# A change to a kernel

A Trainium2 kernel in raw Bass. Each change is traced through the code before it is run; then its result is given, and at the end why.

## The inputs

From the reference program:

~~~python
kernel_name = 'mk_gnn_resnorm_d4_gnn_r8_68a773'
~~~

The reference program's inputs, by name, type and shape:

~~~text
x: float32 [6250, 128]
src: int32 [106250]
dst: int32 [106250]
edge_type_8: int32 [106250]
edge_weight: float32 [106250]
L0_gnn_coef1: float32 [8, 4]
L0_gnn_bases1: float32 [4, 128, 128]
L0_gnn_loopw1: float32 [128, 128]
L0_gnn_bias1: float32 [128]
L0_gnn_coef2: float32 [8, 4]
L0_gnn_bases2: float32 [4, 128, 128]
L0_gnn_loopw2: float32 [128, 128]
L0_gnn_bias2: float32 [128]
L0_gnn_coef3: float32 [8, 4]
L0_gnn_bases3: float32 [4, 128, 128]
L0_gnn_loopw3: float32 [128, 128]
L0_gnn_bias3: float32 [128]
L1_gnn_W: float32 [128, 256]
L1_gnn_b: float32 [128]
L2_gnn_w1: float32 [8, 128, 128]
L2_gnn_sl1: float32 [128, 128]
L2_gnn_b1: float32 [128]
L2_gnn_w2: float32 [8, 128, 128]
L2_gnn_sl2: float32 [128, 128]
L2_gnn_b2: float32 [128]
L3_gnn_W: float32 [128, 256]
L3_gnn_b: float32 [128]
~~~

## The kernel

This version passes the check below. Parts that the changes do not touch are left out, as marked.

~~~python
import concourse.bass as bass
from concourse import mybir
from contextlib import ExitStack
F32 = mybir.dt.float32
BF16 = mybir.dt.bfloat16
I32 = mybir.dt.int32
ALU = mybir.AluOpType
ACT = mybir.ActivationFunctionType
AX = mybir.AxisListType
DVE = mybir.EngineType.DVE
SP = mybir.EngineType.SP
D = 128
# ... lines 13 to 16 left out
WIN = 16
KEYS = WIN * N_RELS
HALF = 8
RING = 2 * HALF
BLOCKS = 8
BLOCK = 104
TILES = BLOCKS * BLOCK
TURNS = TILES // RING
# ... lines 25 to 29 left out
NP = CHUNKS * CHUNK
# ... lines 31 to 33 left out
PARTS = 3
# ... lines 35 to 37 left out
BUCKET = 64
BUCKETS = NP // BUCKET
# ... lines 40 to 47 left out
MAX_SWEEPS = BUCKETS
BLOCK_EDGES = HALF * D
BLOCKS_OF = NP // D
# ... lines 51 to 54 left out
LAYERS = [
    dict(kind=REL, src="x", lin=0, add=("x",), norm=False),
    dict(kind=REL, src="h", lin=1, add=("h",), norm=False),
    dict(kind=REL, src="h", lin=2, add=("h", "x"), norm=True),
    dict(kind=MEAN, mean=0, weighted=True, norm=True),
    dict(kind=REL, src="x", lin=3, add=(), norm=False),
    dict(kind=REL, src="h", lin=4, add=("x",), norm=True),
# ... lines 62 to 74 left out
def edge_passes(eng, P, more, before, turn, opened=None, moved=None):
# ... lines 76 to 83 left out
def edge_chunks(nc, eng, P, more, before, turn, round_end, step, last, lag):
# ... lines 85 to 99 left out
    for c in range(CHUNKS, last):
# ... lines 101 to 110 left out
def sum_chunks(nc, eng, left, turn, group_end, step, last):
# ... lines 112 to 123 left out
    for c in range(CHUNKS, last):
# ... lines 125 to 133 left out
def build(nc, x, x_cols, src, src_cols, dst, etype, weight_cols, coefs, bases, loops, rel_ws, mean_ws, biases, mean_biases, out):
    with ExitStack() as ctx:
# ... lines 136 to 139 left out
        def sem(name):
            return ctx.enter_context(nc.semaphore(name))
# ... lines 142 to 177 left out
        iota = sb("iota", [128, THRESHOLDS + BUCKETS])
# ... lines 179 to 182 left out
        zero = sb("zero", [128, 2 * BLOCKS_OF])
# ... lines 184 to 209 left out
        bucket_of = edges_i[0:BUCKETS, 0:2, 0:BLOCK_EDGES // 2]
        bucket_hot = ring[0:BUCKETS, RING * D:RING * D + BLOCK_EDGES]
        ranked = ring[0:BUCKETS, RING * D + BLOCK_EDGES:RING * D + 2 * BLOCK_EDGES]
        run = sb("run", [D, BLOCK_EDGES])
        before = run[:, 0:HALF * BUCKETS].rearrange("p (s b) -> p s b", b=BUCKETS)
        starts_of = sb("starts_of", [D, RING])
        total = sb("total", [D, BUCKETS])
        below = sb("below", [D, BUCKETS])
# ... lines 218 to 225 left out
        near_off = edges_i[0:WIN, 0:2, :]
        low_lane, high_lane = sb("low_lane", [D, 1]), sb("high_lane", [D, 1])
        share = sb("share", [D, 2, BLOCKS_OF])
        offT2 = wgtT
        dst2_i = pos_i
        past = work[0:BUCKETS, 0:2 * GROUPS].rearrange("p (n g) -> p n g", n=2)
        group_low = sb("group_low", [D, GROUPS])
        group_span = sb("group_span", [1, GROUPS])
        span2 = sb("span2", [1, 2])
        span2_i = sb("span2_i", [1, 2], I32)
        sweeps_i = sb("sweeps_i", [1, 2], I32)
        first_groups = sb("first_groups", [1, GROUPS], I32)
        groups_at = sb("groups_at", [1, GROUPS], I32)
        group_begun = work[0:CHUNKS, 2 * GROUPS:3 * GROUPS]
        chunk_col = sb("chunk_col", [CHUNKS, 2])
        chunk_i = sb("chunk_i", [1, CHUNKS], I32)
        group_end = sb("group_end", [1, CHUNKS + 1], I32)
        y = sb("y", [D, 2, CHUNK])
        rows = sb("rows", [D, 4, SUB, D])
        win_rows = rows_in[0:WIN, :, :]
        nearT = [y[0:WIN, :, :].rearrange("p b n -> p (b n)"), rows[0:WIN, 0:2, :, :].rearrange("p a s d -> p (a s d)")]
        dstT = rows[:, 2:4, :, :].rearrange("p a s d -> p (a s d)")[:, 0:TILES]
        stats = sb("stats", [128, 4, SUB, 6])
        mv = sb("mv", [128, 4, SUB, 2])
        std = sb("std", [128, 4, SUB])
        rstd = sb("rstd", [128, 4, SUB])
        SUM = [bank("sum0"), bank("sum1")]
        MSG = [bank("msg0"), bank("msg1")]
        LIN = [bank("lin0"), bank("lin1")]
        IOTA = bank("iota_ps")
        AGG = bank("agg")
# ... lines 257 to 262 stand in the diff
        weights_in, late_weights_in = sem("weights_in"), sem("late_weights_in")
        dve_step = sem("dve_step")
        src_cast, key_set, low_set = sem("src_cast"), sem("key_set"), sem("low_set")
        turned_in = sem("turned_in")
        tables_set = sem("tables_set")
        row_read = sem("row_read")
        passes_set = sem("passes_set")
        gathered = [sem(f"gathered{s}") for s in range(RING)]
        lent_in, lent_landed, lent_placed = sem("lent_in"), sem("lent_landed"), sem("lent_placed")
        onehot_ready = [sem(f"onehot_ready{q}") for q in range(4)]
        summed = [sem(f"summed{q}") for q in range(4)]
        evacuated = [sem(f"evacuated{q}") for q in range(4)]
        messaged = [sem(f"messaged{h}") for h in range(2)]
        added = sem("added")
        pass_moved = sem("pass_moved")
        waits_passed = sem("waits_passed")
        window_set = sem("window_set")
        win_in = [sem(f"win_in{q}") for q in range(4)]
# ... lines 281 to 287 stand in the diff
        off_in = [sem(f"off_in{h}") for h in range(2)]
        near_ready = [sem(f"near_ready{h}") for h in range(2)]
        expanded = [sem(f"expanded{q}") for q in range(4)]
        lanes_set = sem("lanes_set")
        hot_ready = [sem(f"hot_ready{h}") for h in range(2)]
        counted = [sem(f"counted{h}") for h in range(2)]
        counts_closed, share_set = sem("counts_closed"), sem("share_set")
        group_step, groups_reset = sem("group_step"), sem("groups_reset")
        blocks_set = [sem(f"blocks_set{h}") for h in range(2)]
        flats_step, settle_step = sem("flats_step"), sem("settle_step")
        scaled = [sem(f"scaled{q}") for q in range(4)]
        tagged = [sem(f"tagged{q}") for q in range(4)]
        scattered = [sem(f"scattered{q}") for q in range(4)]
        pass_opened = sem("pass_opened")
        all_scattered = sem("all_scattered")
        past_set, past_in, chunk_found, chunk_turned, groups_set = (
            sem("past_set"), sem("past_in"), sem("chunk_found"), sem("chunk_turned"), sem("groups_set"))
        group_landed = [sem(f"group_landed{g}") for g in range(DEEP)]
        tags_read = sem("tags_read")
        group_hot = sem("group_hot")
        grouped = sem("grouped")
        group_added = sem("group_added")
        sweep_moved = sem("sweep_moved")
        own_turned, own_kept = sem("own_turned"), sem("own_kept")
        agg_ready, combined = sem("agg_ready"), sem("combined")
        round_ends_found, chunk_rounds_found, round_ends_in, round_ends_set = (
            sem("round_ends_found"), sem("chunk_rounds_found"), sem("round_ends_in"), sem("round_ends_set"))
        folded = sem("folded")
        acc_lin, acc_set = sem("acc_lin"), sem("acc_set")
        part = sem("part")
        y_ready, y_kept = sem("y_ready"), sem("y_kept")
# ... lines 319 to 335 left out
        def apart(eng):
            eng.sem_inc(waits_passed, 1)
# ... lines 338 to 348 left out
        def _(sp):
# ... lines 350 to 358 left out
            def lend(l, n, p, between=None):
# ... lines 360 to 363 left out
                for part_of in range(QUAD):
                    if between:
                        between(n, part_of)
                    if part_of == 0:
# ... lines 368 to 371 left out
                    for first in range(D // QUAD * part_of, D // QUAD * (part_of + 1), 8):
# ... lines 373 to 401 left out
            for l in range(2):
# ... lines 403 to 406 left out
                def buckets(n, part_of):
                    i = sp.snap(n * QUAD + (l * TURNS + part_of))
# ... lines 409 to 463 left out
        def _(pool):
# ... lines 465 to 473 left out
            nc.gpsimd.iota(iota[:, THRESHOLDS:THRESHOLDS + BUCKETS], [[BUCKET, BUCKETS]], base=BUCKET, channel_multiplier=0,
# ... lines 475 to 489 left out
            nc.gpsimd.memset(zero[:, :], 0.0).then_inc(lanes_set, 1)
# ... lines 491 to 495 left out
            for l, layer in enumerate(LAYERS):
                r, m = REL_BEFORE[l], MEAN_BEFORE[l]
                if layer["kind"] == MEAN:
                    if m == 0:
# ... lines 500 to 503 left out
                        with pool.Fori(0, P) as p:
# ... lines 505 to 518 left out
                            pool.sem_inc(all_scattered, 1)
                        pool.wait_ge(groups_set, 1)
                        sweeps = pool.value_load(sweeps_i[0:1, 0:1], min_val=1, max_val=MAX_SWEEPS)
                        with pool.Fori(0, sweeps) as p:
                            n = pool.snap(p * ROUNDS)
                            for i in range(ROUNDS):
                                for g in range(DEEP):
                                    G = DEEP * i + g
                                    four = slice(GROUP * G, GROUP * G + GROUP)
# ... lines 528 to 554 left out
                with pool.Fori(0, P) as p:
                    pool.sem_inc(pass_opened, 1)
# ... lines 557 to 575 left out
        def _(act):
            act.sem_inc(evacuated[2], 1)
            act.sem_inc(evacuated[3], 1)
            act.sem_inc(own_kept, 2)
            act.sem_inc(pos_kept, 1)
            act.sem_inc(acc_set, 2)
            act.sem_inc(x_kept, 2)
            for j in range(2):
                act.sem_inc(rows_dma[j], 16)
# ... lines 585 to 598 left out
            act.activation(coef[:, :, :, :].rearrange("p n r b -> p (n r b)"), AGG[:, 0:3 * N_RELS * N_BASES],
# ... lines 600 to 617 left out
            for l, layer in enumerate(LAYERS):
                rel = layer["kind"] == REL
                r = REL_BEFORE[l]
                if rel:
                    chunk_loop(act, lambda c, j, n: start_acc(layer, c, j))
                    def keep_pos(i):
                        act.wait_ge(pos_summed, i + (r * TURNS + 2))
                        act.activation(posT[:, bass.ds(i * HALF + r * (TURNS * HALF), HALF)], AGG[:, 0:HALF], ACT.Copy)\
                           .then_inc(pos_kept, 1)
# ... lines 627 to 638 left out
                else:
# ... lines 640 to 651 left out
                    def weigh_blocks(h, k, i):
                        act.wait_ge(blocks_set[h], k + 1)
                        for t in range(HALF):
                            e = i * RING + HALF * h + t
                            last = act.activation(block_hot[:, h, t, 1, :], block_hot[:, h, t, 0, :], ACT.Copy,
                                                  scale=wgtT[:, e:e + 1])
                        last.then_inc(hot_ready[h], 1)
# ... lines 659 to 689 left out
                def norm_step(c, j, n, end):
                    if is_chunk(c - 2):
                        deviate(c - 2, j)
                    if is_chunk(c - 3):
                        store(act, l, c - 3, 1 - j)
                        if not last_layer:
                            keep_x(n_norm, c - 3, AGG)
# ... lines 697 to 703 left out
        def _(pe):
            for q in (1, 3):
                pe.sem_inc(summed[q], 1)
            pe.sem_inc(lent_placed, 1)
            for h in range(2):
                pe.sem_inc(messaged[h], 1)
            for q in range(4):
                pe.sem_inc(expanded[q], 1)
            for h in range(2):
                pe.sem_inc(counted[h], 1)
            pe.sem_inc(pos_summed, 1)
            pe.sem_inc(grouped, DEEP)
            pe.sem_inc(turned, 2)
            pe.sem_inc(back_turned, 4)
            pe.wait_ge(consts_set, 8)
            def turn_table(tile, banks):
                for b in range(2):
                    for c in range(4):
                        last = nc.tensor.transpose(banks[b][:, c * BLOCK:(c + 1) * BLOCK], tile[:, 4 * b + c, :],
                                                   ident[0:BLOCK, 0:BLOCK])
                    last.then_inc(turned_in, 1)
# ... lines 725 to 736 left out
            nc.tensor.matmul(AGG[:, 0:3 * N_RELS * N_BASES], ones[0:1, :], coef_row[:, :],
                             start=True, stop=True).then_inc(turned_in, 1)
            def back(layer, c, j):
# ... lines 740 to 742 left out
                for s in range(blocks_of(c)):
                    last = nc.tensor.transpose(AGG[:, s * D:(s + 1) * D], rows[:, j, s, :], ident[:, :])
                last.then_inc(back_turned, 1)
# ... lines 746 to 753 left out
            nc.tensor.matmul(AGG[0:CHUNKS, 0:BLOCK], begun_last[:, :], ident[0:BLOCK, 0:BLOCK],
                             start=True, stop=True).then_inc(round_ends_in, 1)
            pe.wait_ge(chunk_rounds_found, 1)
            nc.tensor.matmul(AGG[0:1, 0:CHUNKS], chunk_round[:, :], ident[0:CHUNKS, 0:CHUNKS],
# ... lines 758 to 761 left out
            for l, layer in enumerate(LAYERS):
                rel = layer["kind"] == REL
                r = REL_BEFORE[l]
                if rel:
                    if l == 2:
                        pe.wait_ge(totals_set, 1)
                        pe.wait_ge(pos_kept, 2 * TURNS + 1)
                        nc.tensor.matmul(AGG[:, 0:BUCKETS], ones[0:BUCKETS, :], total[0:BUCKETS, :],
                                         start=True, stop=True).then_inc(totals_in, 1)
                    if l == 0:
                        for n, (first, end) in enumerate(X_LOADS):
                            pe.wait_ge(x_in[n], 16)
                            for c in range(first, end):
                                own(layer, c, c)
                        pe.wait_ge(tables_set, 5)
                    else:
                        pe.wait_ge(rows_ready, 4 + CHUNKS * l)
                        if layer["src"] == "x":
                            pe.wait_ge(x_kept, 2 + CHUNKS * NORM_BEFORE[l])
                        else:
                            pe.wait_ge(y_kept, CHUNKS * KEPT_BEFORE[l])
                        chunk_loop(pe, lambda c, j, n: own(layer, c, j))
                    if layer["lin"] < 3:
                        W = mix_w
                        pe.wait_ge(part, layer["lin"] + 1)
                    else:
                        W = rel_w[:, layer["lin"] - 3, :, :]
                    if l == 2:
                        pe.wait_ge(past_set, 1)
                        nc.tensor.matmul(AGG[:, 0:2 * GROUPS], ones[0:BUCKETS, :], past.rearrange("p n g -> p (n g)"),
                                         start=True, stop=True).then_inc(past_in, 1)
                        pe.wait_ge(chunk_found, 1)
                        nc.tensor.matmul(AGG[0:1, 0:CHUNKS], chunk_col[:, 1:2], ident[0:CHUNKS, 0:CHUNKS],
                                         start=True, stop=True).then_inc(chunk_turned, 1)
                    def opened(p):
# ... lines 797 to 803 stand in the diff
                                                    start=True, stop=True)
                        last.then_inc(pos_summed, 1)
                    def messages_ranking(i, k):
                        messages(i, k)
                        sum_pos(i)
                    def messages(i, k):
                        gathers_there = pe.snap((i * 3 + 2) // QUAD * 16 + (gathers(RING - 1) * r + 16))
                        lent_there = pe.snap((k + 1) // QUAD * 16 + 1)
                        for h in range(2):
                            for q in (2 * h, 2 * h + 1):
                                pe.wait_ge(onehot_ready[q], k + 1)
                                pe.wait_ge(evacuated[(q + 2) % 4], k + 1)
                                for t in range(4):
                                    if 4 * q + t < RING - 1:
                                        pe.wait_ge(gathered[4 * q + t], i * 16 + (GATHER_PASS * r + 16))
                                    else:
                                        pe.wait_ge(gathered[4 * q + t], gathers_there)
                                        pe.wait_ge(lent_placed, lent_there)
                                    last = nc.tensor.matmul(SUM[q % 2][:, t * KEYS:(t + 1) * KEYS], rows_in[:, 4 * q + t, :],
                                                            onehot[:, 4 * q + t, :], start=True, stop=True)
                                last.then_inc(summed[q], 1)
                            for q in (2 * h, 2 * h + 1):
                                pe.wait_ge(evacuated[q], k + 1 + h)
                            pe.wait_ge(added, k * RING + HALF * h + HALF)
                            for n in range(N_RELS):
                                last = nc.tensor.matmul(MSG[h][:, 0:HALF * WIN], W[:, n, :],
                                                        sums[:, h, n, :, :].rearrange("p t v -> p (t v)"),
                                                        start=(n == 0), stop=(n == N_RELS - 1))
                            last.then_inc(messaged[h], 1)
                else:
                    pe.wait_ge(x_kept, 2 + CHUNKS * NORM_BEFORE[l])
                    m = MEAN_BEFORE[l]
                    def own_rows(c, n):
# ... lines 837 to 842 left out
                        for s in range(SUB):
                            at = c * CHUNK + s * D
                            last = nc.tensor.matmul(rows_of[:, s * D:(s + 1) * D], xT[:, at:at + D], mean_wT[:, m, 0, :],
                                                    start=False, stop=(s == SUB - 1))
                        last.then_inc(own_turned, 1)
                    def expand(i, k):
                        for h in range(2):
                            for q in (2 * h, 2 * h + 1):
# ... lines 851 to 853 left out
                                for t in range(4):
                                    e = (4 * (q % 2) + t) * D
                                    last = nc.tensor.matmul(MSG[q % 2][:, t * D:(t + 1) * D], nearT[h][:, e:e + D],
                                                            win_rows[:, 4 * q + t, :], start=True, stop=True)
                                last.then_inc(expanded[q], 1)
                        for h in range(2):
                            pe.wait_ge(hot_ready[h], k + 1)
                            for t in range(HALF):
                                last = nc.tensor.matmul(COUNTED[:, 0:2 * BLOCKS_OF], onehot[:, HALF * h + t, :],
                                                        block_hot[:, h, t, :, :].rearrange("p w b -> p (w b)"),
                                                        start=False, stop=False)
                            last.then_inc(counted[h], 1)
                    pe.wait_ge(folded, 3)
                    if m == 0:
                        pe.wait_ge(rows_ready, 4 + CHUNKS * l)
                        nc.tensor.matmul(COUNTED[:, 0:2 * BLOCKS_OF], ident[:, :], zero[:, :], start=True, stop=False)
# ... lines 870 to 875 left out
                        nc.tensor.matmul(COUNTED[:, 0:2 * BLOCKS_OF], ident[:, :], zero[:, :],
# ... lines 877 to 884 left out
                    def add_up(i, n):
                        x0 = pe.snap(sweeps * (m * GROUPS) + n * DEEP)
                        for g in range(DEEP):
# ... lines 888 to 895 left out
                            for t in range(GROUP):
                                row = group_in[:, g, t, 0:D] if m == 0 else gather_in[:, g, t, :]
                                last = nc.tensor.matmul(MSG[b][:, at * D:(at + 1) * D], row, hots[b][:, at, t, :],
                                                        start=(t == 0), stop=(t == GROUP - 1))
                            last.then_inc(grouped, 1)
                def mix_sums(c, j):
# ... lines 902 to 904 left out
                    for s in range(blocks_of(c)):
                        at = c * CHUNK + s * D
                        last = nc.tensor.matmul(LIN[j][:, s * D:(s + 1) * D], acc[:, at:at + D], mean_wT[:, m, 1, :],
                                                start=True, stop=True)
                    last.then_inc(turned, 1)
                def turn(c, j):
                    pe.wait_ge(y_ready, c + (r * CHUNKS + 1))
                    pe.wait_ge(rows_ready, c + (l * CHUNKS + 3))
                    for s in range(blocks_of(c)):
                        last = nc.tensor.transpose(LIN[j][:, s * D:(s + 1) * D], y[:, j, s * D:(s + 1) * D], ident[:, :])
                    last.then_inc(turned, 1)
                def rel_step(c, j, n, end):
                    if is_chunk(c - 1):
                        turn(c - 1, 1 - j)
                    if layer["norm"] and is_chunk(c - 3):
                        back(layer, c - 3, 1 - j)
                def mean_step(c, j, end):
                    if is_chunk(c - 1):
                        mix_sums(c - 1, 1 - j)
                    if l < len(LAYERS) - 1 and is_chunk(c - 3):
                        back(layer, c - 3, 1 - j)
                if rel:
                    edge_passes(pe, P, more, r, messages, opened)
                    if l == 1:
                        pe.wait_ge(pos_kept, TURNS + 1)
                        pe.wait_ge(lows_set, 1)
                        for b in range(2):
                            if b:
                                pe.wait_ge(lows_read, b)
                            nc.tensor.matmul(AGG[:, 0:4 * BLOCK], ones[0:BLOCK, :], lows[:, b * 4 * BLOCK:(b + 1) * 4 * BLOCK],
                                             start=True, stop=True).then_inc(lows_in, 1)
                        pe.wait_ge(lows_read, 2)
                    opened(more)
                    edge_chunks(nc, pe, P, more, r, messages_ranking if r < 2 else messages, round_end, rel_step,
                                CHUNKS + 3 if layer["norm"] else CHUNKS + 1, LAG if layer["norm"] else SHORT_LAG)
                else:
                    sum_sweeps(pe, left, add_up)
                    sum_chunks(nc, pe, left, add_up, group_end, mean_step, CHUNKS + 3)
        @block.vector
        def _(dve):
            steps_done = [0]
            def link(ins):
                steps_done[0] += 1
                ins.then_inc(dve_step, 1)
# ... lines 949 to 954 stand in the diff
                dve.sem_inc(near_ready[h], 1)
                dve.sem_inc(bucket_used[h], 1)
            dve.sem_inc(group_added, DEEP)
            dve.sem_inc(all_scattered, 1)
            flat = "p c e -> p (c e)"
            dve.wait_ge(dst_in, 16)
            link(nc.vector.tensor_copy(dst_f[:, :, :], dst_i[:, :, :]))
            link(nc.vector.tensor_reduce(low[:, :], dst_f[:, :, :], AX.X, ALU.min))
            link(nc.vector.scalar_tensor_tensor(type_f[:, :, :].rearrange(flat), dst_f[:, :, :].rearrange(flat), FAR,
                                                dst_f[:, :, :].rearrange(flat), ALU.is_lt, ALU.mult))
            link(nc.vector.tensor_reduce(high[:, :], type_f[:, :, :], AX.X, ALU.max))
            link(nc.vector.tensor_tensor(high[:, :], high[:, :], low[:, :], ALU.subtract))
            link(nc.vector.tensor_reduce(span[:, :], high[:, :], AX.X, ALU.max))
            nc.vector.tensor_scalar(low[:, :], low[:, :], float(NP - WIN), None, ALU.min).then_inc(low_set, 1)
            dve.wait_ge(low_set, 1)
            for c in range(BLOCKS):
                ins = nc.vector.tensor_scalar(dst_f[:, c, :], dst_f[:, c, :], low[:, c:c + 1], None, ALU.subtract)
            link(ins)
            dve.wait_ge(turned_in, 1)
            link(nc.vector.tensor_reduce(span_row[:, 0:1], LIN[0][0:1, 0:BLOCK], AX.X, ALU.max))
            for n, more in enumerate((WIN, 0)):
                ins = nc.vector.tensor_scalar(span_i[:, n:n + 1], span_row[:, 0:1], float(more), None, ALU.add)
            link(ins)
            for b in range(2):
                ins = nc.vector.tensor_copy(first_window[:, b * 4 * BLOCK:(b + 1) * 4 * BLOCK], MSG[b][0:1, 0:4 * BLOCK])
            ins.then_inc(row_read, 1)
            nc.vector.tensor_scalar(passes[:, :], span_i[:, :], WIN.bit_length() - 1, None,
                                    ALU.logical_shift_right).then_inc(passes_set, 1)
            dve.wait_ge(type_in, 16)
            link(nc.vector.tensor_copy(type_f[:, :, :], type_i[:, :, :]))
            nc.vector.scalar_tensor_tensor(type_f[:, :, :].rearrange(flat), dst_f[:, :, :].rearrange(flat), float(N_RELS),
                                           type_f[:, :, :].rearrange(flat), ALU.mult, ALU.add).then_inc(key_set, 1)
            dve.wait_ge(consts_set, 11)
            link(nc.vector.tensor_scalar(tile_i[:, :], tile_i[:, :], RING.bit_length() - 1, None, ALU.logical_shift_right))
            link(nc.vector.tensor_scalar(tile_round[:, :], tile_i[:, :], 1.0, None, ALU.add))
            each = [BLOCK, CHUNKS, BLOCKS]
            link(nc.vector.tensor_tensor(begun[:, :, :], low[:, :].unsqueeze(1).broadcast_to(each),
                                         chunk_end[:, :].unsqueeze(2).broadcast_to(each), ALU.is_lt))
            link(nc.vector.tensor_tensor(begun[:, :, :], begun[:, :, :], tile_round[:, :].unsqueeze(1).broadcast_to(each),
                                         ALU.mult))
            nc.vector.tensor_reduce(begun_last[:, :], begun[:, :, :], AX.X, ALU.max).then_inc(round_ends_found, 1)
            dve.wait_ge(round_ends_in, 1)
            nc.vector.tensor_reduce(chunk_round[:, :], AGG[0:CHUNKS, 0:BLOCK], AX.X, ALU.max).then_inc(chunk_rounds_found, 1)
            dve.wait_ge(round_ends_in, 2)
            nc.vector.tensor_copy(round_end[:, 1:CHUNKS + 1], AGG[0:1, 0:CHUNKS]).then_inc(round_ends_set, 1)
            dve.wait_ge(round_ends_set, 1)
            dve.wait_ge(passes_set, 1)
            dve.wait_ge(row_read, 1)
            dve.wait_ge(src_cast, 1)
            dve.wait_ge(lanes_set, 6)
            P = dve.value_load(passes[0:1, 0:1], min_val=1, max_val=MAX_PASSES)
            more = dve.value_load(passes[0:1, 1:2], min_val=0, max_val=MAX_PASSES - 1)
            for l, layer in enumerate(LAYERS):
                rel = layer["kind"] == REL
                r, m = REL_BEFORE[l], MEAN_BEFORE[l]
                if rel and layer["lin"] < 3:
                    n = layer["lin"]
# ... lines 1012 to 1018 stand in the diff
                        for e in range(N_RELS):
                            by = coef[:, n, e, b:b + 1]
                            if b == 0:
                                ins = nc.vector.tensor_scalar(mix_w[:, e, :], basis[:, n, b, :], by, None, ALU.mult)
                            else:
                                ins = nc.vector.scalar_tensor_tensor(mix_w[:, e, :], basis[:, n, b, :], by, mix_w[:, e, :],
                                                                     ALU.mult, ALU.add)
                        if b < N_BASES - 1:
                            link(ins)
                    ins.then_inc(part, 1)
                if layer["kind"] == MEAN and m == 0:
                    nc.vector.tensor_copy(window[:, :], first_window[:, :]).then_inc(window_set, 1)
                link(nc.vector.tensor_copy(IOTA[:, 0:THRESHOLDS + BUCKETS], iota[:, :]))
                if rel:
                    link(nc.vector.tensor_copy(window[:, :], first_window[:, :]))
                if l == 1:
                    dve.wait_ge(late_weights_in, 48)
                    for n in range(2):
                        ins = nc.vector.tensor_tensor(mean_wT[:, n, 0, :], mean_wT[:, n, 0, :], ident[:, :], ALU.add)
                    ins.then_inc(folded, 1)
                    nc.vector.tensor_copy(ones_bf[:, :], ones[0:PARTS, 0:D]).then_inc(folded, 1)
                    for n in range(PARTS):
                        link(nc.vector.tensor_copy(bias_part[:, :], mean_bias[:, :]))
                        link(nc.vector.tensor_copy(bias_part_f[:, n, :], bias_part[:, :]))
                        link(nc.vector.tensor_tensor(mean_bias[:, :], mean_bias[:, :], bias_part_f[:, n, :], ALU.subtract))
                    link(nc.vector.tensor_scalar(mean_bias[:, :], bias_part_f[:, 0, :], ident[0:PARTS, 0:1], None, ALU.mult))
                    for n in range(1, PARTS):
                        ins = nc.vector.scalar_tensor_tensor(mean_bias[:, :], bias_part_f[:, n, :], ident[0:PARTS, n:n + 1],
                                                             mean_bias[:, :], ALU.mult, ALU.add)
                        link(ins)
                    nc.vector.tensor_copy(bias_parts[:, :], mean_bias[:, :]).then_inc(folded, 1)
                if l == 2:
                    dve.wait_ge(totals_in, 1)
                    link(nc.vector.tensor_copy(below[:, :], AGG[:, 0:BUCKETS]))
                    link(nc.vector.scalar_tensor_tensor(before[:, 0, :], IOTA[:, NATURAL:NATURAL + BUCKETS], lane[:, 0:1],
                                                        below[:, :], ALU.is_le, ALU.mult, accum_out=upto[:, 0:1]))
                    for n in range(2):
                        nc.vector.tensor_scalar(past[:, n, :], edge_of[0:BUCKETS, :], float(n * (GROUP * D - 1)),
                                                upto[0:BUCKETS, 0:1], ALU.add, ALU.is_ge).then_inc(group_step, 1)
                    dve.wait_ge(group_step, 2)
                    dve.sem_inc(past_set, 1)
                    dve.wait_ge(past_in, 1)
                    link(nc.vector.tensor_scalar(group_low[:, :], AGG[:, 0:GROUPS], float(BUCKET), None, ALU.mult))
                    link(nc.vector.tensor_scalar(group_begun, group_low[0:CHUNKS, :], chunk_col[:, 0:1], None, ALU.is_lt))
                    link(nc.vector.tensor_reduce(chunk_col[:, 1:2], group_begun, AX.X, ALU.add))
                    link(nc.vector.scalar_tensor_tensor(group_span[:, :], AGG[0:1, GROUPS:2 * GROUPS], float(BUCKET),
                                                        group_low[0:1, :], ALU.mult, ALU.subtract))
                    dve.sem_inc(chunk_found, 1)
                    link(nc.vector.tensor_reduce(span2[:, 0:1], group_span[:, :], AX.X, ALU.max))
                    for n, more_nodes in enumerate((SPAN, 0)):
                        ins = nc.vector.tensor_scalar(span2_i[:, n:n + 1], span2[:, 0:1], float(more_nodes), None, ALU.add)
                    link(ins)
# ... lines 1071 to 1073 left out
                    link(nc.vector.tensor_scalar(chunk_i[:, :], AGG[0:1, 0:CHUNKS], float(DEEP - 1), None, ALU.add))
                    nc.vector.tensor_scalar(group_end[:, 1:CHUNKS + 1], chunk_i[:, :], DEEP.bit_length() - 1, None,
                                            ALU.logical_shift_right).then_inc(groups_set, 1)
                    dve.wait_ge(pos_kept, 2 * TURNS + 1)
                def onehots(h, i, k):
                    dve.wait_ge(summed[2 * h + 1], k + 1)
                    each = [D, 4, KEYS]
                    for q in (2 * h, 2 * h + 1):
                        nc.vector.tensor_tensor(onehot[:, 4 * q:4 * q + 4, :], IOTA[:, 0:KEYS].unsqueeze(1).broadcast_to(each),
                                                keyT[:, bass.ds(i * RING + 4 * q, 4)].unsqueeze(2).broadcast_to(each),
                                                ALU.is_equal).then_inc(onehot_ready[q], 1)
                def adds(h, i, k):
                    _, starts = nc.values_load_multi_w_load_instructions(
                        window[0:1, bass.ds(i * RING + HALF * h, HALF)], engines=[DVE], min_val=0, max_val=NP - WIN,
                        skip_runtime_bounds_check_because="starts are destinations, held to NP - WIN on the chip")
                    dve.wait_ge(messaged[h], k + 2)
                    for s in range(HALF):
                        dve.wait_ge(added, k * RING + (RING + HALF * h + s))
                        at = bass.ds(starts[s], WIN)
                        nc.vector.tensor_tensor(acc[:, at], MSG[h][:, s * WIN:(s + 1) * WIN], acc[:, at],
                                                ALU.add).then_inc(added, 1)
                def flats():
                    nc.vector.tensor_copy(off_i, dst_f).then_inc(flats_set, 1)
                    dve.wait_ge(tables_set, 4)
                    nc.vector.tensor_scalar(pad[:, :], offT[:, PADS:TILES], FAR / 2, None, ALU.is_ge).then_inc(flats_step, 1)
                    nc.vector.tensor_scalar(pad_bucket[:, :], dst_f[:, BLOCKS - 1, :], FAR / 2, float(PAD_BUCKET),
                                            ALU.is_ge, ALU.mult).then_inc(flats_step, 1)
                    dve.wait_ge(src_flat_in, 16)
                    nc.vector.tensor_scalar(bucket_i, bucket_i, BUCKET.bit_length() - 1, None,
                                            ALU.logical_shift_right).then_inc(flats_step, 1)
                    dve.wait_ge(flats_step, 3)
                    nc.vector.scalar_tensor_tensor(offT[:, PADS:TILES], pad[:, :], 0.5, offT[:, PADS:TILES],
                                                   ALU.is_lt, ALU.mult).then_inc(flats_step, 1)
                    nc.vector.scalar_tensor_tensor(srcT[:, PADS:TILES], pad[:, :], float(PAD_BUCKET * BUCKET), srcT[:, PADS:TILES],
# ... lines 1108 to 1114 stand in the diff
                def rank(i):
                    n = dve.snap(i + r * TURNS)
                    half = BLOCK_EDGES // 2
                    for h in range(2):
                        dve.wait_ge(bucket_in[h], n * 16 + 16)
# ... lines 1120 to 1138 stand in the diff
                        if t >= HALF:
                            dve.wait_ge(settle_step, done + (t - HALF + 1))
                        nc.vector.scalar_tensor_tensor(before[:, t % HALF, :], IOTA[:, THRESHOLDS:THRESHOLDS + BUCKETS],
                                                       srcT[:, bass.ds(i * RING + t, 1)], below[:, :], ALU.is_le, ALU.mult,
                                                       accum_out=starts_of[:, t:t + 1]).then_inc(settle_step, 1)
                    dve.wait_ge(settle_step, done + RING)
                    at = bass.ds(i * RING, RING)
                    nc.vector.scalar_tensor_tensor(posT[:, at], starts_of[:, :], -1.0, posT[:, at],
                                                   ALU.add, ALU.add).then_inc(settle_step, 1)
                    dve.wait_ge(settle_step, done + (RING + 1))
                def destinations():
                    for c in range(BLOCKS):
                        ins = nc.vector.tensor_scalar(lows[:, c * BLOCK:(c + 1) * BLOCK], ident[0:BLOCK, 0:BLOCK],
                                                      low[:, c:c + 1], None, ALU.mult)
                    ins.then_inc(lows_set, 1)
                    for b in range(2):
                        part_of = slice(b * 4 * BLOCK, (b + 1) * 4 * BLOCK)
                        dve.wait_ge(lows_in, b + 1)
                        nc.vector.tensor_tensor(dstT[:, part_of], offT[:, part_of], AGG[:, 0:4 * BLOCK], ALU.add).then_inc(lows_read, 1)
                    dve.wait_ge(lows_read, 2)
                    link(nc.vector.tensor_scalar(dstT, dstT, float(N_NODES - 1), None, ALU.min))
                def locate(i, k):
                    at = bass.ds(i * RING, RING)
                    done = dve.snap(k * 9)
                    nc.vector.tensor_copy(block_i[:, :], srcT[:, at]).then_inc(place_step, 1)
                    nc.vector.tensor_scalar(since[:, :], offT[:, at], high_lane[:, 0:1], None, ALU.is_lt).then_inc(place_step, 1)
                    dve.wait_ge(place_step, done + 1)
                    nc.vector.tensor_scalar(block_i[:, :], block_i[:, :], D.bit_length() - 1, None,
                                            ALU.logical_shift_right).then_inc(place_step, 1)
                    dve.wait_ge(place_step, done + 2)
                    nc.vector.scalar_tensor_tensor(inside[:, :], offT[:, at], low_lane[:, 0:1], since[:, :], ALU.is_ge, ALU.mult)\
                      .then_inc(place_step, 1)
                    dve.wait_ge(place_step, done + 3)
                    nc.vector.tensor_scalar(block_of[:, :], block_i[:, :], gone[:, 0:1], None, ALU.add).then_inc(place_step, 1)
                    nc.vector.tensor_tensor(away[:, :], posT[:, at], aside[:, :], ALU.subtract).then_inc(place_step, 1)
                    dve.wait_ge(place_step, done + 5)
                    nc.vector.scalar_tensor_tensor(lane_of[:, :], block_of[:, :], -float(D), srcT[:, at], ALU.mult, ALU.add)\
                      .then_inc(place_step, 1)
                    dve.wait_ge(place_step, done + 6)
                    nc.vector.tensor_tensor(away[:, :], away[:, :], inside[:, :], ALU.mult).then_inc(place_step, 1)
                    dve.wait_ge(place_step, done + 8)
                    nc.vector.tensor_tensor(pos_i[:, at], away[:, :], aside[:, :], ALU.add).then_inc(place_set, 1)
                    nc.vector.tensor_scalar(aside[:, :], aside[:, :], float(RING * D), None, ALU.add).then_inc(place_step, 1)
# ... lines 1182 to 1198 left out
                def scales(h, i, k):
                    for q in (2 * h, 2 * h + 1):
                        dve.wait_ge(expanded[q], k + 2)
                        dve.wait_ge(scattered[q], k * 64 + OPENED)
                        nc.vector.tensor_tensor(scat[:, 4 * q:4 * q + 4, 0:D], MSG[q % 2][:, :].rearrange("p (t d) -> p t d", d=D),
                                                wgtT[:, bass.ds(i * RING + 4 * q, 4)].unsqueeze(2).broadcast_to([D, 4, D]),
                                                ALU.mult).then_inc(scaled[q], 1)
# ... lines 1206 to 1214 left out
                def group_adds(b, i, n):
# ... lines 1216 to 1220 left out
                    for g in range(GROUP):
                        dve.wait_ge(group_added, x0 + (DEEP + GROUP * b + g))
                        at = bass.ds(starts[g], SPAN)
                        nc.vector.tensor_tensor(acc[:, at], MSG[b][:, g * SPAN:(g + 1) * SPAN], acc[:, at],
                                                ALU.add).then_inc(group_added, 1)
# ... lines 1226 to 1234 left out
                def sweep_end(p, m):
                    nc.vector.tensor_scalar(groups_at[:, :], groups_at[:, :], float(SPAN), float(NP - SPAN),
                                            ALU.add, ALU.min).then_inc(sweep_moved, 1)
                    nc.vector.tensor_scalar(IOTA[:, NATURAL:NATURAL + D], IOTA[:, NATURAL:NATURAL + D], float(SPAN), None,
                                            ALU.add).then_inc(sweep_moved, 1)
                    dve.wait_ge(sweep_moved, left * (2 * m) + p * 2 + 2)
                    apart(dve)
                if rel:
# ... lines 1243 to 1252 left out
                    def moved(p):
                        nc.vector.tensor_scalar(window[:, :], window[:, :], float(WIN), float(NP - WIN),
                                                ALU.add, ALU.min).then_inc(pass_moved, 1)
                        nc.vector.tensor_scalar(IOTA[:, 0:KEYS], IOTA[:, 0:KEYS], float(KEYS), None, ALU.add)\
# ... lines 1257 to 1259 left out
                else:
                    m = MEAN_BEFORE[l]
                    if m == 0:
# ... lines 1263 to 1270 left out
                        with dve.Fori(0, P) as p:
# ... lines 1272 to 1292 left out
                            nc.vector.tensor_scalar(low_lane[:, :], low_lane[:, :], float(WIN), None, ALU.add)
                            nc.vector.tensor_scalar(high_lane[:, :], high_lane[:, :], float(WIN), None, ALU.add)
                            nc.vector.tensor_scalar(near_lane[:, :], near_lane[:, :], float(WIN), None, ALU.add)
# ... lines 1296 to 1298 left out
                            nc.vector.tensor_scalar(window[:, :], window[:, :], float(WIN), float(NP - WIN),
                                                    ALU.add, ALU.min).then_inc(window_set, 1)
# ... lines 1301 to 1309 left out
                def combine(c, j):
# ... lines 1311 to 1315 left out
                    for s in range(blocks_of(c)):
                        b = c * SUB + s
                        ins = nc.vector.scalar_tensor_tensor(y[:, j, s * D:(s + 1) * D], LIN[j][:, s * D:(s + 1) * D],
                                                             share[:, 1 if layer["weighted"] else 0, b:b + 1],
                                                             hT[:, b * D:(b + 1) * D], ALU.mult, ALU.add)
                    ins.then_inc(combined, 1)
                    dve.wait_ge(combined, m * CHUNKS + c + 1)
                    for s in range(blocks_of(c)):
                        ins = nc.vector.bn_stats(stats[:, j, s, :], y[:, j, s * D:(s + 1) * D])
                    ins.then_inc(stats_done, 1)
                def columns(c, j, end):
# ... lines 1327 to 1332 left out
                    if not layer["add"]:
                        ins = nc.vector.tensor_scalar(new, acc[:, at], 0.0, None, ALU.max)
                    else:
                        ins = nc.vector.scalar_tensor_tensor(new, acc[:, at], 0.0, nodes[layer["add"][0]][:, at], ALU.max, ALU.add)
                        if len(layer["add"]) == 2:
                            ins.then_inc(part, 1)
                            dve.wait_ge(part, c + 4)
                            ins = nc.vector.tensor_tensor(new, new, nodes[layer["add"][1]][:, at], ALU.add)
                    ins.then_inc(y_ready, 1)
# ... lines 1342 to 1345 left out
                def moments(c, j):
                    dve.wait_ge(turned, c + (l * CHUNKS + 3))
                    for s in range(blocks_of(c)):
                        ins = nc.vector.bn_stats(stats[:, j, s, :], LIN[j][:, s * D:(s + 1) * D])
                    ins.then_inc(stats_done, 1)
                def variances(c, j):
                    dve.wait_ge(stats_done, c + (n_norm * CHUNKS + 1))
                    apart(dve)
                    for s in range(blocks_of(c)):
                        ins = nc.vector.bn_aggr(mv[:, j, s, :], stats[:, j, s, :])
                    ins.then_inc(var_ready, 1)
                def normalise(c, j, n):
# ... lines 1358 to 1362 left out
                    for s in range(blocks_of(c)):
                        new = (LIN[j] if rel else y[:, j, :])[:, s * D:(s + 1) * D]
                        ins = nc.vector.tensor_scalar(rows[:, j, s, :], new, mv[:, j, s, 0:1],
                                                      rstd[:, j, s:s + 1], ALU.subtract, ALU.mult)
                    ins.then_inc(rows_ready, 1)
# ... lines 1368 to 1379 left out
                def mean_step(c, j, end):
                    if is_chunk(c):
                        dve.wait_ge(group_added, sweeps * (m * GROUPS) + left * GROUPS + end * DEEP + DEEP)
                        dve.sem_inc(agg_ready, 1)
# ... lines 1384 to 1458 left out
~~~

## The check

Each version is built for the chip and then run in the instruction-level simulator with its race detector on. The run must end, and the outputs must be finite and agree with the reference within bounds. A version can fail by a data race, a semaphore race, a deadlock, NaN or inf, wrong values, a read of memory that it has not written, or a refusal by the build. The simulator fills memory that was never written with NaN and refuses most reads of bytes that still belong to an earlier tile.

## Change 1, to the kernel above

~~~diff
--- before.py
+++ after.py
@@ -257,6 +257,7 @@
         near_lane = IOTA[:, THRESHOLDS + BUCKETS:THRESHOLDS + BUCKETS + 1]
         inside, since, aside = (
             IOTA[:, THRESHOLDS + BUCKETS + 1 + n * RING:THRESHOLDS + BUCKETS + 1 + (n + 1) * RING] for n in range(3))
+        so_far = AGG[0:BUCKETS, 0:BLOCK_EDGES // 2]
         COUNTED = LIN[0]
         consts_set = sem("consts_set")
         src_in, dst_in, type_in, wgt_in = sem("src_in"), sem("dst_in"), sem("type_in"), sem("wgt_in")
@@ -281,7 +282,7 @@
         src_flat_in, flats_set, flats_out = sem("src_flat_in"), sem("flats_set"), sem("flats_out")
         bucket_in = [sem(f"bucket_in{h}") for h in range(2)]
         bucket_used = [sem(f"bucket_used{h}") for h in range(2)]
-        rank_step, ranked_set, pos_summed, pos_kept = sem("rank_step"), sem("ranked_set"), sem("pos_summed"), sem("pos_kept")
+        rank_step, rank_used, pos_summed, pos_kept = sem("rank_step"), sem("rank_used"), sem("pos_summed"), sem("pos_kept")
         totals_set, totals_in = sem("totals_set"), sem("totals_in")
         lows_set, lows_in, lows_read, pass_step = sem("lows_set"), sem("lows_in"), sem("lows_read"), sem("pass_step")
         place_set, place_step = sem("place_set"), sem("place_step")
@@ -797,7 +798,7 @@
                         pe.wait_ge(pass_opened, P * r + p + 1)
                         apart(pe)
                     def sum_pos(i):
-                        pe.wait_ge(ranked_set, i + (r * TURNS + 1))
+                        pe.wait_ge(rank_used, i * 2 + (2 * r * TURNS + 3))
                         pe.wait_ge(pos_kept, i + (r * TURNS + 1))
                         for t in range(HALF):
                             last = nc.tensor.matmul(AGG[:, t:t + 1], ranked[:, t * D:(t + 1) * D], ones[0:BUCKETS, 0:1],
@@ -949,6 +950,7 @@
                 dve.wait_ge(dve_step, steps_done[0])
             dve.sem_inc(added, RING)
             dve.sem_inc(rows_ready, 4)
+            dve.sem_inc(rank_used, 1)
             for q in (2, 3):
                 dve.sem_inc(scaled[q], 1)
             for h in range(2):
@@ -1012,7 +1014,7 @@
                     if l == 2:
                         dve.wait_ge(rank_step, 4 * TURNS + 1)
                         nc.vector.tensor_scalar(total[0:BUCKETS, :], ident[0:BUCKETS, 0:BUCKETS],
-                                                run[0:BUCKETS, BLOCK_EDGES - 1:BLOCK_EDGES], None, ALU.mult).then_inc(totals_set, 1)
+                                                so_far[:, BLOCK_EDGES // 2 - 1:BLOCK_EDGES // 2], None, ALU.mult).then_inc(totals_set, 1)
                     dve.wait_ge(tables_set, 5)
                     dve.wait_ge(weights_in, 16 * 4)
                     for b in range(N_BASES):
@@ -1108,7 +1110,7 @@
                                                    ALU.mult, ALU.add).then_inc(flats_step, 1)
                     nc.vector.tensor_tensor(bucket_i[:, BLOCKS - 1, :], bucket_i[:, BLOCKS - 1, :], pad_bucket[:, :],
                                             ALU.add).then_inc(flats_set, 1)
-                    nc.vector.memset(run[:, :], 0.0).then_inc(rank_step, 1)
+                    nc.vector.tensor_copy(so_far[:, BLOCK_EDGES // 2 - 1:BLOCK_EDGES // 2], zero[0:BUCKETS, 0:1]).then_inc(rank_step, 1)
                     nc.vector.tensor_scalar(chunk_col[:, 0:1], lane[0:CHUNKS, :], 1.0, float(CHUNK),
                                             ALU.add, ALU.mult).then_inc(flats_step, 1)
                     dve.wait_ge(flats_step, 6)
@@ -1120,19 +1122,18 @@
                         nc.vector.tensor_scalar(bucket_hot[:, h * half:(h + 1) * half], bucket_of[:, h, :], lane[0:BUCKETS, 0:1],
                                                 None, ALU.is_equal).then_inc(bucket_used[h], 1)
                     for h in range(2):
+                        part_of = slice(h * half, (h + 1) * half)
                         dve.wait_ge(bucket_used[h], n + 2)
                         dve.wait_ge(rank_step, n * 2 + (h + 1))
-                        hot = bucket_hot[:, h * half:(h + 1) * half]
-                        last = BLOCK_EDGES - 1 if h == 0 else half - 1
-                        nc.vector.tensor_tensor_scan(run[0:BUCKETS, h * half:(h + 1) * half], hot,
+                        dve.wait_ge(rank_used, n * 2 + (h + 1))
+                        if h == 0:
+                            dve.wait_ge(pos_kept, n + 1)
+                        nc.vector.tensor_tensor_scan(so_far, bucket_hot[:, part_of],
                                                      IOTA[0:BUCKETS, KEYS:KEYS + 1].broadcast_to([BUCKETS, half]),
-                                                     run[0:BUCKETS, last:last + 1], ALU.add, ALU.max).then_inc(rank_step, 1)
-                    dve.wait_ge(pos_summed, n + 1)
-                    for h in range(2):
-                        part_of = slice(h * half, (h + 1) * half)
+                                                     so_far[:, half - 1:half], ALU.add, ALU.max).then_inc(rank_step, 1)
                         dve.wait_ge(rank_step, n * 2 + (h + 2))
-                        ins = nc.vector.tensor_tensor(ranked[:, part_of], run[0:BUCKETS, part_of], bucket_hot[:, part_of], ALU.mult)
-                    ins.then_inc(ranked_set, 1)
+                        nc.vector.tensor_tensor(ranked[:, part_of], so_far, bucket_hot[:, part_of], ALU.mult)\
+                           .then_inc(rank_used, 1)
                 def settle(i):
                     done = dve.snap(i * (RING + 1))
                     for t in range(RING):
~~~

### Trace

1. Hunks in order.
- New view `so_far = AGG[0:BUCKETS, 0:512]` in PSUM.
- Semaphore `ranked_set` becomes `rank_used`.
- `sum_pos` on PE waits `rank_used >= 2i + 2rT + 3` (T = TURNS) instead of `ranked_set`.
- DVE seeds `rank_used` with 1.
- At l == 2, `total` takes its scalar from `so_far[:, 511:512]` instead of `run[.., 1023]`.
- `flats` clears one column of `so_far` from `zero` instead of `run`.
- `rank` scans 512 edges at a time into `so_far`, multiplies after each scan, and waits on `rank_used` and `pos_kept`. The wait on `pos_summed` is gone.

2. Size and shape. BLOCK_EDGES = 8 * 128 = 1024, so half = 512 fp32 = 2048 bytes, exactly one PSUM bank. TILES = 832 and T = 52. Both scan halves use the same bytes, and no space is added.

3. Are the operands legal? The scan has in0 `bucket_hot` (ring, SBUF), in1 `IOTA[.., KEYS]` (PSUM), initial value `so_far[:, 511:512]` (PSUM, [P,1]), and output in AGG. The Trainium skill (PSUM) allows VectorE one tensor input from PSUM and says pointer scalars do not count. There is one tensor input, so this is allowed. The multiply reads `so_far` from PSUM and `bucket_hot` from SBUF, also one. `total` reads `ident` from SBUF with a PSUM pointer scalar. The copy reads `zero` in SBUF. `bank(...)` is left out, but the same AGG column type serves fp32 sums, and nothing printed suggests a narrower write.

4. Does the scan destroy its own initial value? The output ends at column 511, the column holding the initial value. It is taken on entry, and column 511 is the last element produced, so the carry from half 0 to half 1 and to the next turn is always the newest total. For h=0 the old code took column 1023, and for h=1 column 511. Both were the previous half's last element, so the values agree.

5. First trip, n=0. After `flats`, rank_step = 1 and rank_used = 1. For h=0: rank_step >= 1, rank_used >= 1, and pos_kept >= 1 (seeded by ACT). The scan makes rank_step 2, the multiply waits 0+0+2 = 2, and rank_used becomes 2. For h=1: rank_step >= 2, rank_used >= 2, scan, rank_step 3, multiply waits 3, rank_used 3. PE waits 2*0+3 = 3. This matches, and the second scan cannot overwrite half 0 before its multiply has finished.

6. Middle trip, n=20 with r=0. At the start rank_step = 41 and rank_used = 41. The waits are 41, 41 and pos_kept >= 21. pos_kept starts at 1, and `keep_pos(19)` brings it to 21. So ACT has read columns 0..7 from turn 19 before the scan overwrites them. PE for turn 20 waits rank_used >= 43, the value after both multiplies. Then n=21 waits pos_kept >= 22, so DVE, PE and ACT take turns on the AGG bank.

7. What did the removed `pos_summed, n + 1` protect? It protected `ranked`, read by PE in turn n-1. `keep_pos` for turn n-1 waits `pos_summed >= n+1` before it increments pos_kept to n+1. The new wait therefore implies the old one, and `ranked` is not overwritten early.

8. Last trip, r=1, i=51, n=103. The waits are rank_step 207 and 208, ending at 209. 4T+1 = 209 is the l == 2 wait. rank_used ends at 209, and PE waits 102 + 104 + 3 = 209. The counts meet.

9. Does column 511 survive between turns and layers? `sum_pos` writes only columns 0..7. With `start=True` it clears bits rather than data, as the Trainium skill (PSUM) says, and DVE ignores the bits. At l == 1 the lows matmul writes AGG columns 0:416, leaving 511 alone. It waits `pos_kept, TURNS + 1`, so layer 0's ranking is over. `destinations` has DVE wait for both `lows_in` values, and itself reads AGG before later scans. `back` writes up to column 511, but layers 0 and 1 have norm False, so rel_step skips it. The carry stands.

10. Is the clear in `flats` safe against the bank's earlier users? DVE read the round ends itself. The coefficient matmul is read by ACT into `coef`, and DVE needs that table behind `tables_set, 5` before its mixing. `zero` is set by the pool behind `lanes_set, 6`. Whether `own` in layer 0 ever uses AGG is left out.

11. Can the new wait close a cycle? `rank(i)` now needs ACT's `keep_pos(i-1)`. Before, it needed only PE's `sum_pos(i-1)`, which ACT's step follows. PE's `sum_pos(i)` already waits for the same `keep_pos(i-1)`, so ACT must reach it without turn i+1. A cycle needs ACT to run `keep_pos(i-1)` after evacuating turn i while DVE ranks before `onehots` of i. Those call sites are left out, and the index form of `keep_pos(i)` matches the same turn.

12. The l == 2 read of `so_far[:, 511:512]`. It waits only rank_step 209. PE's last `sum_pos` writes columns 0..7 of the same bank and quadrants, and ACT then reads them. The bytes differ, but the skill counts bank times quadrant. What else orders DVE? After the last turn PE issues `sum_pos`, and then the rel_step of the closing chunks, up to `turn(CHUNKS - 1)`, which increments `turned`. PE matmuls complete in program order. `rows_ready` must grow by CHUNKS in layer 1 as well; its printed increments are all on DVE, and filling `rows` from LIN needs a wait on `turned`. If DVE does that copy, the last `turned` puts it after `sum_pos`. The copy for layers without norm is left out. ACT's `keep_pos` read against this DVE read is read against read on different columns, several chunk steps later. The printed `pos_kept, 2 * TURNS + 1` on DVE comes only afterwards.

13. The write side after that read: PE's totals matmul into AGG waits `totals_set, 1` and `pos_kept, 2 * TURNS + 1`, so it cannot overrun the read. `below` is read after `totals_in`. This closes.

14. Weighing. The counts, carry values, operand rules and per-turn bank handover all close. The riskiest new access is the scan into AGG beside ACT's read, closed by `dve.wait_ge(pos_kept, n + 1)`. What remains is the l == 2 read, whose order rests on the unseen chunk steps; a bank conflict there would be the first failure. The forecast is a pass, with a data race as the chief alternative.

Verdict before the run: it passes the check (chance of passing: 70 in 100).

### Result

The version failed with a data race.

~~~text
PsumBankConflict: PSUM bank conflict (core 0): DVE READ(agg) and the earlier Activation READ(agg) both use PSUM bank 7, partitions 0-31, and nothing orders them: the earlier instruction is Activation instruction #608 and engine DVE is only synchronized with Activation instructions through #607.
Prior Instruction I-30618 : ACT Activation out=[dt.float32@posT_set:R[Activation_tmp_30616][[832, 128], [1, 8]]] in=[dt.float32@agg_set:[[512, 128], [1, 8]], 0, 1, 0] func=ActivationFunctionType.Copy  update:S[pos_kept]++1
Current Instruction I-47856 : DVE TensorScalarPtr wait:S[rank_step]>=209 out=[dt.float32@total_set:[[104, 104], [1, 104]]] in=[dt.float32@ident_set:[[128, 104], [1, 104]], dt.float32@agg_set+511:[[512, 104], [1, 1]]] op0=AluOpType.mult reverse0=False op1=AluOpType.bypass reverse1=False apply_transpose=False is_tensor_scalar_addr=False is_scalar_tensor_tensor=False is_tensor_tensor_scan=False negate_second_output=False  update:S[totals_set]++1
~~~

## Trying a fix

Step 12 met this pair of reads. Activation #608 is the last `keep_pos` read of AGG columns 0..7, and the DVE read of column 511 for `total` waits only `rank_step` 209. DVE knows Activation through #607. It needs `pos_kept` at `2 * TURNS + 1` before that read.

~~~diff
--- before.py
+++ after.py
@@ -1014,4 +1014,5 @@
                     if l == 2:
                         dve.wait_ge(rank_step, 4 * TURNS + 1)
+                        dve.wait_ge(pos_kept, 2 * TURNS + 1)
                         nc.vector.tensor_scalar(total[0:BUCKETS, :], ident[0:BUCKETS, 0:BUCKETS],
                                                 so_far[:, BLOCK_EDGES // 2 - 1:BLOCK_EDGES // 2], None, ALU.mult).then_inc(totals_set, 1)
~~~

The seed of 1 and 104 `keep_pos` calls bring `pos_kept` to 105, exactly the awaited count, and the last increment follows the conflicting read. ACT reaches it in layer 1, before anything that needs `totals_set`, so no cycle is visible. PE's totals matmul already waits for both engines. A later AGG conflict hidden by this stop remains possible, but the printed handovers after `totals_set` are unchanged, so a pass is likely. Chance of passing: 91 in 100.

The patched version passed the check.

The run confirms that DVE's wait for `pos_kept` 105 removes the race and ends without a deadlock; the patched version was not run on a chip. The patch cures the fault and keeps the whole change. It orders DVE's `total` step, and the layer 2 work that DVE issues after it, behind ACT's last `keep_pos` copy. Step 12 had met this pair of reads but had not called it a fault: it took the pair for harmless. DVE's later printed `dve.wait_ge(pos_kept, 2 * TURNS + 1)` is now redundant. That ACT reaches the count in layer 1 rested on left-out call sites.

## Why change 1 failed

The deciding rule is in the message and in the Trainium skill (PSUM): two engines may not access one bank and quadrant at once, ScalarE read with VectorE read included, even at disjoint columns. Before the change `total` took its scalar from `run` in SBUF, so no AGG read stood here. A chip could be harmed if the reads overlap, with error 1004 and wrong data. Whether these two would overlap is not run.

The trace in hindsight. Step 12 reached the exact pair and dropped it: "read against read on different columns, several chunk steps later". Neither ground orders anything. The skill counts reads against reads and ignores columns, a point the step itself had made with "the skill counts bank times quadrant". Elapsed chunk steps are no wait. The argument through `turned` says nothing of ACT's copy, which PE's increments do not cover.

The printed count was enough. Step 6's own arithmetic, carried to n = 103, gives a DVE wait of 104 against a final value of 105, and step 12 noted that DVE's `pos_kept, 2 * TURNS + 1` "comes only afterwards". Step 8 checked the last trip for `rank_step` and `rank_used` but left out `pos_kept`. The patched version adds the wait for 105 ahead of the read.

Step 14 put the doubt on unseen chunk steps and forecast a pass. The other counts, 209 for both semaphores and 43 at n = 20, recount correctly.

To carry over. When a carried value moves from SBUF into a PSUM bank that another engine reads, check every later access to it, the one after the loop too, for a semaphore order against each access of that engine to the same bank and quadrant that could overlap it. Here that meant a wait for ACT's final increment. Without such an order, a read against a read in other columns of the same bank and quadrant still conflicts.
